# A change to a kernel

A Trainium2 kernel in Tile for eight cores. Each change is traced through the code before it is run; then its result is given, and at the end why.

## The inputs

From the reference program:

~~~python
kernel_name = 'mk_flamingo_gated_d1_seqx_r4_825e32'
~~~

The reference program's inputs, by name, type and shape, before any split over the cores:

~~~text
x: bfloat16 [4, 512, 512]
ctx_1024: bfloat16 [4, 512, 256]
g_xattn: bfloat16 [1]
g_ffn: bfloat16 [1]
L0_xattn_Wq: bfloat16 [128, 256]
L0_xattn_bq: bfloat16 [128]
L0_xattn_Wk: bfloat16 [128, 256]
L0_xattn_bk: bfloat16 [128]
L0_ffn_W_up: bfloat16 [2048, 512]
L0_ffn_W_gate: bfloat16 [2048, 512]
L0_ffn_W_down: bfloat16 [512, 2048]
~~~

## The kernel

This version passes the check below.

~~~python
import ml_dtypes
import numpy as np
import concourse.bass as bass
import concourse.tile as tile
from concourse import mybir
from concourse.libnrt import PhysicalAddress, get_dma_mask_from_physical, logical_to_physical_core_id
F32 = mybir.dt.float32
BF16 = mybir.dt.bfloat16
U16 = mybir.dt.uint16
ALU = mybir.AluOpType
ACT = mybir.ActivationFunctionType
AX = mybir.AxisListType
ET = mybir.EngineType
G8 = [list(range(8))]
NW = 2048 * 512
def input_shard_spec():
    b = ("core_a", "core_b")
    e = ("core_a", "core_b", "hbm")
    return {
        "x": (b, "hbm", None),
        "ctx_1024": (b, None, None),
        "L0_ffn_W_up": (e, None),
        "L0_ffn_W_gate": (e, None),
        "L0_ffn_W_down": (None, e),
    }
def kernel(tc, ins, outs):
    with (
        tc.sbuf_pool(name="sb", bufs=1) as sb,
        tc.psum_pool(name="ps", bufs=1) as pp,
        tc.manual_schedule(engines={ET.PE, ET.Activation, ET.DVE, ET.Pool, ET.SP}),
    ):
        _body(tc, ins, outs, sb, pp)
def _body(tc, ins, outs, sb, pp):
    nc = tc.nc
    V, S, PE = nc.vector, nc.scalar, nc.tensor
    out = outs[0][:, :, :].flatten_outer_dims()
    x_in = ins["x"][:, :, :].flatten_outer_dims()
    ctx_in = ins["ctx_1024"][:, :, :].flatten_outer_dims()
    def T(shape, dt, name):
        return sb.tile(shape, dt, name=name)
    def PB(k, shape, dt=F32):
        return pp.tile(shape, dt, name=f"bank{k}", tag=f"bank{k}")
    zw = T([128, 128], BF16, "zw")
    V.memset(zw[:], 0.0)
    ident = T([128, 128], BF16, "ident")
    V.memset(ident[:], 1.0)
    nc.gpsimd.affine_select(out=ident[:], in_=ident[:], compare_op=ALU.is_equal, fill=0.0, base=0, pattern=[[-1, 128]], channel_multiplier=1)
    wraw = T([128, 3, 1024], BF16, "wraw")
    xs = T([128, 2, 512], BF16, "xs")
    cs = T([128, 4, 256], BF16, "cs")
    wqk = T([128, 2, 256], BF16, "wqk")
    bqk = T([128, 2], BF16, "bqk")
    gg = T([128, 2], BF16, "gg")
    for k in range(2):
        nc.sync.dma_start(out=cs[:, 2 * k:2 * k + 2], in_=ctx_in[k * 256:(k + 1) * 256].rearrange("(t p) c -> p t c", p=128))
    nc.sync.dma_start(out=wqk[:, 1], in_=ins["L0_xattn_Wk"][:, :])
    nc.sync.dma_start(out=wqk[:, 0], in_=ins["L0_xattn_Wq"][:, :])
    nc.sync.dma_start(out=xs[:], in_=x_in.rearrange("(t p) d -> p t d", p=128))
    nc.sync.dma_start(out=wraw[:, 0].rearrange("p (j d) -> p j d", j=2), in_=ins["L0_ffn_W_up"][:, :].rearrange("(j p) d -> p j d", p=128))
    nc.gpsimd.dma_start(out=bqk[:, 1:2], in_=ins["L0_xattn_bk"][:].unsqueeze(1))
    nc.gpsimd.dma_start(out=gg[:, 0:1], in_=ins["g_xattn"][:].unsqueeze(0).to_broadcast([128, 1]))
    nc.gpsimd.dma_start(out=bqk[:, 0:1], in_=ins["L0_xattn_bq"][:].unsqueeze(1))
    nc.gpsimd.dma_start(out=gg[:, 1:2], in_=ins["g_ffn"][:].unsqueeze(0).to_broadcast([128, 1]))
    nc.sync.dma_start(out=wraw[:, 1].rearrange("p (j d) -> p j d", j=2), in_=ins["L0_ffn_W_gate"][:, :].rearrange("(j p) d -> p j d", p=128))
    nc.sync.dma_start(out=wraw[:, 2].rearrange("p (t e) -> p t e", t=4), in_=ins["L0_ffn_W_down"][:, :].rearrange("(t p) e -> p t e", p=128))
    S.preload_act_table_set("natural_log_exp_and_others")
    stat_all = T([128, 9, 2, 2], BF16, "stat_all")
    stat_d = T([128, 9, 2], BF16, "stat_d")
    w_all = [[T([128, 8, 4, 128], BF16, f"w_all{m}{j}") if m + j else None for j in range(2)] for m in range(2)]
    w_first = [T([128, 8, 256], BF16, f"w_first{c}") for c in range(2)]
    wd_all = [T([128, 8, 512], BF16, f"wd_all{j}") for j in range(2)]
    o_all = [T([128, 8, n], BF16, f"o_all{k}") for k, n in enumerate((256, 256, 256, 256))]
    with tc.collective(
        replica_groups=G8,
        shared_outs=[stat_all[:, 0:8], stat_d[:, 0:8], w_first[0][:], w_first[1][:]] + [w_all[m][j][:] for m in range(2) for j in range(2) if m + j] + [t[:] for t in wd_all] + [t[:] for t in o_all],
        sems=13,
    ) as cc:
        def bcast(k, dst, src, pat="R p f -> S p R f"):
            n = cc.remote_dma_broadcast_einops(dst, src, remote_sem=cc.sems[k], repeat=pat)
            cc.wait_inc(cc.sems[k], n, acquire=[dst])
        onesb = T([128, 128], BF16, "onesb")
        V.memset(onesb[:], 1.0)
        invd = T([128, 128], BF16, "invd")
        V.memset(invd[:], 1.0 / 512)
        unit = T([128, 128], BF16, "unit")
        V.memset(unit[:], 1.0 / NW)
        eps_hi = 1e-8 * NW / 128
        eps_hi, eps_lo = float(np.float32(eps_hi).astype(ml_dtypes.bfloat16)), eps_hi - float(np.float32(eps_hi).astype(ml_dtypes.bfloat16))
        V.memset(stat_all[:, 8, 0], eps_hi)
        V.memset(stat_all[:, 8, 1], eps_lo)
        V.memset(stat_d[:, 8, 0:1], eps_hi)
        V.memset(stat_d[:, 8, 1:2], eps_lo)
        two = T([128, 2], BF16, "two")
        V.memset(two[:, 0:1], 2.0)
        V.memset(two[:, 1:2], -1.0)
        pst = T([128, 2], F32, "pst")
        pair = T([128, 2, 2], BF16, "pair")
        pair_d = T([128, 2], BF16, "pair_d")
        c192 = T([128, 1], F32, "c192")
        V.memset(c192[:], 192.0)
        eps = T([128, 1], F32, "eps")
        V.memset(eps[:], 1e-5)
        wmp = PB(1, [128, 128])
        def warm(n, o=wmp[:]):
            for _ in range(n):
                PE.matmul(o, zw[:], zw[:], start=True, stop=True)
        warm(19)
        cT = T([128, 2, 512], BF16, "cT")
        pc = [PB(3, [128, 512], BF16), PB(4, [128, 512], BF16)]
        for t in range(4):
            for c in range(2):
                PE.transpose(pc[c][:, t * 128:(t + 1) * 128], cs[:, t, c * 128:(c + 1) * 128], ident[:])
        wqkT = T([128, 2, 2, 128], BF16, "wqkT")
        pw = [PB(2, [128, 2, 128], BF16), PB(7, [128, 2, 128], BF16)]
        for m in (1, 0):
            for c in range(2):
                PE.transpose(pw[m][:, c], wqk[:, m, c * 128:(c + 1) * 128], ident[:])
        pxt = PB(0, [128, 4, 256], BF16)
        def xtrans(j, src, dst):
            for t in range(2):
                PE.transpose(dst[:, j, t * 128:(t + 1) * 128], src[:, t, j * 128:(j + 1) * 128], ident[:])
        S.copy(cT[:, 0], pc[0][:])
        V.tensor_copy(cT[:, 1], pc[1][:])
        S.copy(wqkT[:, 1], pw[1][:])
        V.tensor_copy(wqkT[:, 0], pw[0][:])
        bqf = T([128, 2], F32, "bqf")
        xT = T([128, 4, 256], BF16, "xT")
        xhT = T([128, 4, 258], BF16, "xhT")
        nc.gpsimd.memset(xhT[:, :, 256:258], 1.0)
        tg = T([128, 2], F32, "tg")
        def tanh_exp(k):
            S.activation(out=tg[:, k:k + 1], in_=gg[:, k:k + 1], func=ACT.Exp, scale=2.0)
        def tanh_steps(k):
            g = tg[:, k:k + 1]
            V.tensor_scalar(out=g, in0=g, scalar1=1.0, scalar2=None, op0=ALU.add)
            yield
            V.reciprocal(g, g)
            yield
            V.tensor_scalar(out=g, in0=g, scalar1=-2.0, scalar2=1.0, op0=ALU.mult, op1=ALU.add)
            yield
        tanh_exp(0)
        tanh0 = tanh_steps(0)
        warm(6)
        B = [5, 6, 3, 4]
        Bt = [1, 5, 6, 3]
        qkT = T([128, 2, 512], BF16, "qkT")
        pq = [[PB(B[2 - 2 * m + n], [128, 256]) for n in range(2)] for m in range(2)]
        for m in (1, 0):
            for n in range(2):
                for c in range(2):
                    PE.matmul(pq[m][n][:], wqkT[:, m, c], cT[:, c, n * 256:(n + 1) * 256], start=(c == 0), stop=(c == 1))
        for j in range(4):
            xtrans(j, xs, pxt)
        st6 = T([128, 2, 6], F32, "st6")
        mv = T([128, 2, 2], F32, "mv")
        R1 = T([128, 2], F32, "R1")
        xh = T([128, 2, 512], BF16, "xh")
        wabs = T([128, 3, 1024], U16, "wabs")
        wTp = [None] * 3
        def w_abs(m, lo):
            V.tensor_scalar(out=wabs[:, m, lo:], in0=wraw[:, m, lo:].bitcast(U16), scalar1=0x7FFF, scalar2=None, op0=ALU.bitwise_and)
        def w_transpose(m, bank, js=(0, 1)):
            if 0 in js:
                wTp[m] = PB(bank, [128, 1024], BF16)
            for j in js:
                for t in range(4):
                    if m < 2:
                        src = wraw[:, m].rearrange("p (j d) -> p j d", j=2)[:, j, t * 128:(t + 1) * 128]
                    else:
                        src = wraw[:, 2].rearrange("p (t e) -> p t e", t=4)[:, t, j * 128:(j + 1) * 128]
                    PE.transpose(wTp[m][:, (j * 4 + t) * 128:(j * 4 + t + 1) * 128], src, ident[:])
        misc = PB(7, [128, 512])
        def w_sum(m):
            ops = []
            for k in range(8):
                a = wabs[:, m, k * 128:(k + 1) * 128].bitcast(BF16)
                if m == 0 and k < 4:
                    ops += [(wraw[:, m, k * 128:(k + 1) * 128], two[:, 1:2]), (a, two[:, 0:1])]
                else:
                    ops.append((a, onesb[:, 0:1]))
            for k, (a, b) in enumerate(ops):
                PE.matmul(misc[:, m:m + 1], a, b, start=(k == 0), stop=(k == len(ops) - 1))
        def qk_evac(m, n, eng):
            o, b = qkT[:, m, n * 256:(n + 1) * 256], bqf[:, m:m + 1]
            if eng is V:
                V.tensor_scalar(out=o, in0=pq[m][n][:], scalar1=b, scalar2=None, op0=ALU.add)
            else:
                S.activation(out=o, in_=pq[m][n][:], func=ACT.Identity, bias=b)
        for m in (1, 0):
            nc.gpsimd.tensor_copy(bqf[:, m:m + 1], bqk[:, m:m + 1])
        nc.gpsimd.tensor_scalar(out=wabs[:, 0, 0:512].bitcast(BF16), in0=wraw[:, 0, 0:512], scalar1=0.0, scalar2=None, op0=ALU.max)
        w_transpose(0, 2)
        V.bn_stats(out=st6[:, 0], in_=xs[:, 0])
        next(tanh0)
        V.bn_stats(out=st6[:, 1], in_=xs[:, 1])
        next(tanh0)
        qk_evac(1, 0, S)
        qk_evac(1, 1, V)
        qk_evac(0, 0, S)
        for t in range(2):
            V.bn_aggr(out=mv[:, t], in_=st6[:, t])
        next(tanh0)
        S.activation(out=R1[:], in_=mv[:, :, 1], func=ACT.Ln, bias=eps[:])
        S.activation(out=R1[:], in_=R1[:], func=ACT.Exp, scale=-0.5)
        qk_evac(0, 1, S)
        S.copy(xT[:], pxt[:])
        w_abs(0, 512)
        w_abs(1, 0)
        pe = [None] * 4
        pt = [None] * 4
        pS = [None] * 4
        PT = T([128, 4, 4, 128], BF16, "PT")
        nmx = T([128, 4], BF16, "nmx")
        w = T([128, 4], F32, "w")
        y = T([128, 4, 256], BF16, "y")
        def energy(i):
            pe[i] = PB(B[i], [128, 512])
            PE.matmul(pe[i][:], qkT[:, 0, i * 128:(i + 1) * 128], qkT[:, 1], start=True, stop=True)
        def rowmax(i):
            with nc.allow_low_precision("the shift of a softmax"):
                V.tensor_reduce(out=nmx[:, i:i + 1], in_=pe[i][:], axis=AX.X, op=ALU.max, negate=True)
        def energy_t(i):
            pt[i] = PB(Bt[i], [128, 4, 128])
            for j in range(4):
                PE.matmul(pt[i][:, j], qkT[:, 1, j * 128:(j + 1) * 128], qkT[:, 0, i * 128:(i + 1) * 128], start=(j == 0), stop=False)
        def shift(i):
            PE.matmul(pt[i][:], nmx[:, i:i + 1].to_broadcast([128, 128]), ident[:].unsqueeze(1).to_broadcast([128, 4, 128]), start=False, stop=True)
        def expo(i):
            S.activation(out=PT[:, i].rearrange("p a b -> p (a b)"), in_=pt[i][:].rearrange("p a b -> p (a b)"), func=ACT.Exp)
        def xmix(i):
            pS[i] = PB(Bt[i], [128, 258])
            for j in range(4):
                PE.matmul(pS[i][:, 0:257], PT[:, i, j], xhT[:, j, 0:257], start=(j == 0), stop=(j == 3))
        def recip(i):
            V.reciprocal(w[:, i:i + 1], pS[i][:, 256:257])
        def mixed(i):
            V.scalar_tensor_tensor(out=y[:, i], in0=pS[i][:, 0:256], scalar=w[:, i:i + 1], in1=xT[:, i], op0=ALU.mult, op1=ALU.add)
        scl = T([128, 4], F32, "scl")
        inv = T([128, 4], F32, "inv")
        qa = [T([128, 512], BF16, f"qa{k}") for k in range(6)]
        qw = [T([128, 512], BF16, f"qw{k}") for k in range(6)]
        def q_round(m, j, eng, lo=0, hi=512):
            k = m * 2 + j
            src = wTp[m][:, j * 512 + lo:j * 512 + hi]
            if eng is V:
                V.tensor_scalar(out=qa[k][:, lo:hi], in0=src, scalar1=inv[:, m:m + 1], scalar2=192.0, op0=ALU.mult, op1=ALU.add)
            else:
                S.activation(out=qa[k][:, lo:hi], in_=src, func=ACT.Identity, scale=inv[:, m:m + 1], bias=c192[:])
        def q_clip(m, j, lo=0, hi=512):
            k = m * 2 + j
            V.tensor_scalar(out=qa[k][:, lo:hi], in0=qa[k][:, lo:hi], scalar1=193.0, scalar2=191.0, op0=ALU.min, op1=ALU.max)
        def q_send(m, j, lo=0, hi=512):
            k = m * 2 + j
            V.tensor_scalar(out=qw[k][:, lo:hi], in0=qa[k][:, lo:hi], scalar1=192.0, scalar2=None, op0=ALU.subtract)
            if k == 0:
                c = lo // 256
                bcast(2 + 10 * c, w_first[c][:], qw[k][:, lo:hi])
            else:
                dst = wd_all[j][:] if m == 2 else w_all[m][j][:].rearrange("p r t e -> p r (t e)")
                bcast(2 + k, dst, qw[k][:])
        pxh = PB(0, [128, 4, 256], BF16)
        def split(hi, lo, src):
            with nc.allow_low_precision("the two halves of one number"):
                V.tensor_copy(hi, src)
                yield
                V.tensor_tensor(out=lo, in0=src, in1=hi, op=ALU.subtract)
                yield
        energy(0)
        energy(1)
        energy_t(0)
        w_sum(1)
        w_sum(0)
        rowmax(0)
        def norm_rows(t, eng):
            eng.tensor_scalar(out=xh[:, t], in0=xs[:, t], scalar1=mv[:, t, 0:1], scalar2=R1[:, t:t + 1], op0=ALU.subtract, op1=ALU.mult)
        norm_rows(0, V)
        norm_rows(1, nc.gpsimd)
        hi_lo = split(pair[:, 0], pair[:, 1], misc[:, 0:2])
        next(hi_lo)
        shift(0)
        expo(0)
        energy(2)
        for t in range(2):
            for j in range(4):
                PE.transpose(pxh[:, j, t * 128:(t + 1) * 128], xh[:, t, j * 128:(j + 1) * 128], ident[:])
            if t == 0:
                energy(3)
        S.activation(out=xhT[:, :, 0:256], in_=pxh[:], func=ACT.Identity, scale=tg[:, 0:1])
        energy_t(1)
        rowmax(1)
        next(hi_lo)
        bcast(0, stat_all[:, 0:8], pair[:], "R p h f -> S p R h f")
        shift(1)
        expo(1)
        energy_t(2)
        PE.matmul(misc[:, 8:44], unit[:], stat_all[:].rearrange("p r h f -> p (r h f)"), start=True, stop=True)
        rowmax(2)
        shift(2)
        expo(2)
        energy_t(3)
        rowmax(3)
        V.tensor_reduce(out=scl[:, 0:2], in_=misc[:, 8:44].rearrange("p (a f) -> p f a", f=2), axis=AX.X, op=ALU.add)
        V.reciprocal(inv[:, 0:2], scl[:, 0:2])
        shift(3)
        expo(3)
        for c in range(2):
            q_round(0, 0, V, c * 256, c * 256 + 256)
        xmix(0)
        for c in range(2):
            q_clip(0, 0, c * 256, c * 256 + 256)
        for c in range(2):
            q_send(0, 0, c * 256, c * 256 + 256)
            if c == 0:
                recip(0)
        xmix(1)
        def wd_abs(h):
            S.activation(out=wabs[:, 2, h * 512:h * 512 + 512].bitcast(BF16), in_=wraw[:, 2, h * 512:h * 512 + 512], func=ACT.Abs, accum_out=pst[:, h:h + 1])
        wd_abs(0)
        mixed(0)
        recip(1)
        s1 = T([128, 256], BF16, "s1")
        S.activation(out=s1[:], in_=pS[1][:, 0:256], func=ACT.Copy, scale=w[:, 1:2])
        nc.gpsimd.tensor_tensor(out=y[:, 1], in0=s1[:], in1=xT[:, 1], op=ALU.add)
        xmix(2)
        pS3 = [PB(4, [128, 128]), PB(Bt[3], [128, 130])]
        for c in (1, 0):
            n = 128 + c
            for j in range(4):
                PE.matmul(pS3[c][:, 0:n], PT[:, 3, j], xhT[:, j, c * 128:c * 128 + n], start=(j == 0), stop=(j == 3))
        recip(2)
        w_transpose(1, 0, (0,))
        q_round(1, 0, S)
        mixed(2)
        pM = misc[:, 256:512]
        for n, i in enumerate((0, 2, 1)):
            PE.matmul(pM, invd[:], y[:, i], start=(n == 0), stop=False)
        V.reciprocal(w[:, 3:4], pS3[1][:, 128:129])
        for c in (1, 0):
            o = slice(c * 128, c * 128 + 128)
            V.scalar_tensor_tensor(out=y[:, 3, o], in0=pS3[c][:, 0:128], scalar=w[:, 3:4], in1=xT[:, 3, o], op0=ALU.mult, op1=ALU.add)
        PE.matmul(pM, invd[:], y[:, 3], start=False, stop=True)
        ph = PB(Bt[3], [128, 2, 512], BF16)
        for i in range(4):
            for t in range(2):
                PE.transpose(ph[:, t, i * 128:(i + 1) * 128], y[:, i, t * 128:(t + 1) * 128], ident[:])
        hT = T([128, 4, 256], BF16, "hT")
        sq = T([128, 4, 256], BF16, "sq")
        x2 = T([128, 2, 512], BF16, "x2")
        w_transpose(1, 0, (1,))
        q_clip(1, 0)
        def center(i):
            V.tensor_tensor(out=hT[:, i], in0=y[:, i], in1=pM, op=ALU.subtract)
            S.activation(out=sq[:, i], in_=hT[:, i], func=ACT.Square)
        center(0)
        q_send(1, 0)
        for i in range(1, 4):
            center(i)
        wd_abs(1)
        q_round(0, 1, V)
        q_clip(0, 1)
        V.tensor_tensor(out=sq[:, 0:2], in0=sq[:, 0:2], in1=sq[:, 2:4], op=ALU.add)
        q_send(0, 1)
        V.tensor_tensor(out=pst[:, 0:1], in0=pst[:, 0:1], in1=pst[:, 1:2], op=ALU.add)
        for _ in split(pair_d[:, 0:1], pair_d[:, 1:2], pst[:, 0:1]):
            pass
        bcast(1, stat_d[:, 0:8], pair_d[:])
        q_round(1, 1, V)
        q_clip(1, 1)
        q_send(1, 1)
        tanh_exp(1)
        for t in range(2):
            S.copy(x2[:, t], ph[:, t])
        def wtile(m, j, r, t):
            if m + j:
                return w_all[m][j][:, r, t]
            return w_first[t // 2][:, r, (t % 2) * 128:(t % 2 + 1) * 128]
        def proj(m, j, r2, bank):
            b = PB(bank, [128, 2, 256])
            for u in range(2):
                for t in range(4):
                    PE.matmul(b[:, u], wtile(m, j, r2 * 2 + u, t), hT[:, t], start=(t == 0), stop=(t == 3))
            return b
        ups = [PB(Bt[r2], [128, 2, 256]) for r2 in range(3)]
        def up0(r2, ts):
            for t in ts:
                for u in range(2):
                    PE.matmul(ups[r2][:, u], wtile(0, 0, r2 * 2 + u, t), hT[:, t], start=(t + u == 0), stop=(t == 3 and u == 1))
        for ts in ((0,), (1,), (2, 3)):
            for r2 in range(3):
                up0(r2, ts)
            if ts == (0,):
                w_transpose(2, 4)
        pv = PB(7, [128, 512])
        for j in range(2):
            PE.matmul(pv[:, 0:256], invd[:], sq[:, j], start=(j == 0), stop=(j == 1))
        ups.append(proj(0, 0, 3, Bt[3]))
        xx = T([128, 2, 128], F32, "xx")
        R = T([128, 256], F32, "R")
        Rl = T([128, 2], F32, "Rl")
        S.activation(out=R[:], in_=pv[:, 0:256], func=ACT.Ln, bias=eps[:])
        S.activation(out=R[:], in_=R[:], func=ACT.Exp, scale=-0.5)
        S.preload_act_table_set("silu_and_others")
        hid = T([128, 2, 8, 256], BF16, "hid")
        def flat(a):
            return a.rearrange("p a b -> p (a b)")
        def upscale(pu):
            su = sb.tile([128, 2, 256], F32, name="su", tag="su", bufs=3)
            V.tensor_tensor(out=su[:], in0=pu[:], in1=R[:].unsqueeze(1).to_broadcast([128, 2, 256]), op=ALU.mult)
            sl = sb.tile([128, 512], F32, name="sl", tag="sl", bufs=4)
            S.activation(out=sl[:], in_=flat(su[:]), func=ACT.Silu, scale=scl[:, 0:1])
            return sl
        def gated(j, r2, sl, pg):
            V.tensor_tensor(out=flat(hid[:, j, r2 * 2:r2 * 2 + 2]), in0=sl[:], in1=flat(pg[:]), op=ALU.mult)
        sls = [upscale(u) for u in ups[:3]]
        gs = [proj(1, 0, 0, 2)]
        PE.matmul(pv[:, 272:290], unit[:], stat_d[:].rearrange("p r h -> p (r h)"), start=True, stop=True)
        gated(0, 0, sls[0], gs[0])
        for t in range(2):
            V.tensor_tensor_reduce(out=xx[:, t], in0=R[:, t * 128:(t + 1) * 128], in1=ident[:], scale=1.0, scalar=0.0, op0=ALU.mult, op1=ALU.add, accum_out=Rl[:, t:t + 1])
        V.tensor_reduce(out=scl[:, 2:3], in_=pv[:, 272:290].unsqueeze(1), axis=AX.X, op=ALU.add)
        sls.append(upscale(ups[3]))
        V.reciprocal(inv[:, 2:3], scl[:, 2:3])
        gs.append(proj(1, 0, 1, 0))
        gated(0, 1, sls[1], gs[1])
        q_round(2, 0, V)
        gs.append(proj(1, 0, 2, 1))
        q_clip(2, 0)
        gated(0, 2, sls[2], gs[2])
        q_send(2, 0)
        gs.append(proj(1, 0, 3, 5))
        pu = [proj(0, 1, 0, 6)]
        q_round(2, 1, V)
        gated(0, 3, sls[3], gs[3])
        q_clip(2, 1)
        sl = [upscale(pu[0])]
        q_send(2, 1)
        pu.append(proj(0, 1, 1, 3))
        for _ in tanh_steps(1):
            pass
        cf = T([128, 2], F32, "cf")
        V.tensor_scalar(out=cf[:], in0=Rl[:], scalar1=scl[:, 1:2], scalar2=scl[:, 2:3], op0=ALU.mult, op1=ALU.mult)
        V.tensor_scalar(out=cf[:], in0=cf[:], scalar1=tg[:, 1:2], scalar2=None, op0=ALU.mult)
        sl.append(upscale(pu[1]))
        pg = [proj(1, 1, 0, 2)]
        gated(1, 0, sl[0], pg[0])
        pg.append(proj(1, 1, 1, 0))
        gated(1, 1, sl[1], pg[1])
        for r2, a in ((2, 1), (3, 5)):
            pu.append(proj(0, 1, r2, a))
            sl.append(upscale(pu[r2]))
        for r2, a in ((2, 4), (3, 6)):
            pg.append(proj(1, 1, r2, a))
            gated(1, r2, sl[r2], pg[r2])
        om = T([128, 2, 512], BF16, "om")
        pieces = [(0, 0, 256), (0, 256, 512), (1, 0, 256), (1, 256, 512)]
        for k, (t, lo, hi) in enumerate(pieces):
            po = PB([3, 2, 0, 1][k], [128, hi - lo])
            for j in range(2):
                for r in range(8):
                    PE.matmul(po[:], hid[:, j, r, t * 128:(t + 1) * 128], wd_all[j][:, r, lo:hi], start=(j == 0 and r == 0), stop=(j == 1 and r == 7))
            V.scalar_tensor_tensor(out=om[:, t, lo:hi], in0=po[:], scalar=cf[:, t:t + 1], in1=x2[:, t, lo:hi], op0=ALU.mult, op1=ALU.add)
        outv = out.rearrange("(r t p) d -> t p r d", r=8, t=2)
        for arm in tc.SwitchCoreId([ET.Pool, ET.SP], n=256):
            rank = arm.logical % 8
            phys = [logical_to_physical_core_id(arm.logical - rank + r, arm.node_id_4, trn_type="TRN2") for r in range(8)]
            dst = PhysicalAddress.from_phys(phys[0])
            mask = [get_dma_mask_from_physical(p, phys[0]) for p in phys]
            total = sum(bin(m).count("1") for m in mask[1:])
            for k, (t, lo, hi) in enumerate(pieces):
                if rank:
                    cc.remote_dma(
                        o_all[k][:, rank],
                        om[:, t, lo:hi],
                        remote_sem=cc.sems[8 + k],
                        pid=dst.pnc,
                        routing_id=dst.rid,
                        dma_engine_mask=mask[rank],
                    )
                else:
                    nc.sync.dma_start(out=outv[t][:, 0, lo:hi], in_=om[:, t, lo:hi])
                    cc.wait_inc(cc.sems[8 + k], total, acquire=[o_all[k][:]])
                    nc.sync.dma_start(out=outv[t][:, 1:8, lo:hi], in_=o_all[k][:, 1:8])
~~~

## The check

Each version is built for the chip and then run in the instruction-level simulator with its race detector on. The run must end, and the outputs must be finite and agree with the reference within bounds. A version can fail by a data race, a semaphore race, a deadlock, NaN or inf, wrong values, a read of memory that it has not written, or a refusal by the build. The simulator fills memory that was never written with NaN and refuses most reads of bytes that still belong to an earlier tile. Tile gives a tile its slot at its first write; tiles of one tag take their slots in the order in which the code first writes them, while other ready work may be reordered; a deadlock over slots is found when the kernel is built. The race detector takes semaphore waits and drains, with what follows from them, as order. Queue order serves between TensorE's matmuls and transposes, except in the row-tile case below; on another engine it does not order a compute instruction's write after an earlier compute instruction's read, whatever the distance. It also counts as data races, when nothing orders them, two engines on one PSUM bank and 32-partition quadrant, reads included; two matmuls from different row tiles of one tiling mode into one bank and quadrant; and two Pool instructions in which different Q7 cores both read or both write the same 16 partitions, the cores being counted from each operand's start partition. A wait on an engine's compute instruction covers its earlier compute instructions. Most reads of SBUF or PSUM bytes last written under another tensor's name are refused, padding included.

## Change 1, to the kernel above

~~~diff
--- before.py
+++ after.py
@@ -274,22 +274,21 @@
         def norm_rows(t, eng):
             eng.tensor_scalar(out=xh[:, t], in0=xs[:, t], scalar1=mv[:, t, 0:1], scalar2=R1[:, t:t + 1], op0=ALU.subtract, op1=ALU.mult)
         norm_rows(0, V)
-        norm_rows(1, nc.gpsimd)
         hi_lo = split(pair[:, 0], pair[:, 1], misc[:, 0:2])
         next(hi_lo)
+        norm_rows(1, V)
+        next(hi_lo)
+        bcast(0, stat_all[:, 0:8], pair[:], "R p h f -> S p R h f")
         shift(0)
         expo(0)
         energy(2)
+        energy(3)
         for t in range(2):
             for j in range(4):
                 PE.transpose(pxh[:, j, t * 128:(t + 1) * 128], xh[:, t, j * 128:(j + 1) * 128], ident[:])
-            if t == 0:
-                energy(3)
         S.activation(out=xhT[:, :, 0:256], in_=pxh[:], func=ACT.Identity, scale=tg[:, 0:1])
         energy_t(1)
         rowmax(1)
-        next(hi_lo)
-        bcast(0, stat_all[:, 0:8], pair[:], "R p h f -> S p R h f")
         shift(1)
         expo(1)
         energy_t(2)
@@ -346,7 +345,6 @@
         hT = T([128, 4, 256], BF16, "hT")
         sq = T([128, 4, 256], BF16, "sq")
         x2 = T([128, 2, 512], BF16, "x2")
-        w_transpose(1, 0, (1,))
         q_clip(1, 0)
         def center(i):
             V.tensor_tensor(out=hT[:, i], in0=y[:, i], in1=pM, op=ALU.subtract)
@@ -389,6 +387,7 @@
             for r2 in range(3):
                 up0(r2, ts)
             if ts == (0,):
+                w_transpose(1, 0, (1,))
                 w_transpose(2, 4)
         pv = PB(7, [128, 512])
         for j in range(2):
~~~

### Trace

1. Hunks in order.
 - a: `norm_rows(1, nc.gpsimd)` becomes `norm_rows(1, V)`, between the two `next(hi_lo)`. It touches xs, mv, R1, xh[:, 1].
 - b: the second `next(hi_lo)` and `bcast(0, ...)` move ahead of `shift(0)`. They touch misc (bank 7), pair, stat_all, `cc.sems[0]`.
 - c: `energy(3)` moves ahead of all xh transposes. It touches bank 4 and qkT.
 - d: `w_transpose(1, 0, (1,))` leaves its place before `q_clip(1, 0)`. It touches bank 0, columns 512..1023 of wTp[1].
 - e: the same call returns inside the up0 loop, in the branch `if ts == (0,)`, before `w_transpose(2, 4)`.

2. Hunk a: is the new operand set legal on the Vector engine? in0 is xs in SBUF; the scalars mv[:, t, 0:1] and R1[:, t:t + 1] are both F32 [128, 1], so they share a dtype as the Trainium skill's page on DVE scalar operands requires. `norm_rows(0, V)` has the identical form. xs comes from its DMA, mv from `bn_aggr` and R1 from the Ln/Exp pair, all written earlier in the code. xh[:, 1] is read by the transposes at t == 1, after the write in program order. Does a wait depend on the removed Pool instruction? Pool's next work on these data is the add into y[:, 1], which reads s1 and xT and not xh. Closed.

3. Hunk b: does pair exist in full before the broadcast? The generator yields after `V.tensor_copy(hi, src)` and again after `V.tensor_tensor(out=lo, in0=src, in1=hi, ...)`. The two `next` calls therefore write pair[:, 0] and then pair[:, 1], and only then does `bcast` read pair[:]. The subtract has one PSUM input, misc, and one SBUF input, pair[:, 0], which is legal.
 misc[:, 0:2] was written by `w_sum(1)` and `w_sum(0)` earlier. The next TensorE write to bank 7 is `misc[:, 8:44]`, after the broadcast, and it is a tracked dependence. stat_all[:, 0:8] still has only that matmul as its reader, and semaphore 0 still has one broadcast and one `wait_inc`. Closed.

4. Hunk c: does `energy(3)` find bank 4 free? The previous bank 4 tile is pq[0][1] (B[2 - 0 + 1] = B[3] = 4), read by `qk_evac(0, 1, S)`, earlier in the code. Bank 3 for energy(2) is pq[0][0], read by `qk_evac(0, 0, S)`. Neither evacuation waits on the xh transposes. The transposes write pxh in bank 0, which energy(3) does not touch. Later, pt[3] takes bank 3 after `rowmax(2)` and pS3[0] takes bank 4 after `rowmax(3)`; both stay in the same order. No cycle arises.

5. Hunks d and e: who writes wTp[1][:, 512:1024] before its first read? `w_transpose(1, 0, (0,))` sets `wTp[m] = PB(bank, [128, 1024], BF16)` and loops only j = 0, t = 0..3. The column starts are 0, 128, 256, 384, so columns 0..511 are written, bytes 0..1023 of bank 0.
 With j = 1 the starts are 512, 640, 768, 896, bytes 1024..2047. Those four transposes now stand in the up0 loop.

6. Does a reader stand earlier? `q_round(1, 0, S)` has k = 2 and reads `wTp[m][:, j * 512 + lo:j * 512 + hi]` = columns 0..511: written. `q_round(1, 1, V)` reads columns 512..1023. It stands after `bcast(1, stat_d[:, 0:8], pair_d[:])` and before `tanh_exp(1)`, whereas the up0 loop follows the definitions of wtile and proj. In program order the read precedes the write.
 Dependencies follow the code's order: the later transposes become a write after this read, so they are held until it is done. The read is never held for them, and `tc.manual_schedule` names all five engines. No wait goes from the read to a later writer, so this is not a deadlock and not an unordered pair.

7. What do bytes 1024..2047 of bank 0 hold at that read? The preceding bank 0 tile is pxh, [128, 4, 256] BF16 = 2048 bytes per partition, fully written by the eight xh transposes; before it pxt had the same size. The upper half of the slot was last written as pxh, while the read is under wTp[1]. The j = 0 transposes have even counts on aligned words, so they do not spill past byte 1023. The check refuses this VectorE read of bytes last written under another tensor's name, so the run stops there.
 Were it tolerated, qw[3] would carry transposed xh data quantised as gate weights; that is later than the refusal.

8. Remaining place: `w_transpose(2, 4)` after the moved call uses bank 4, whose last tile pS3[0] is read before hT exists. `proj(1, 0, 1, 0)` reuses bank 0 after the moved transposes. Neither adds an earlier fault.

9. Weighing: hunks a, b and c close. Hunks d and e leave `q_round(1, 1, V)` reading the second half of wTp[1] before any write to it, on every schedule that keeps dependencies. The forecast is a refused read of bytes that still belong to pxh.

Verdict before the run: it reads memory that it has not written, or goes out of bounds (chance of passing: 2 in 100).

### Result

The version read memory that it had not written, or went out of bounds.

~~~text
concourse.bass_interp.WorkerFailure: Worker process crashed during simulation: 1 (exit code 1), 2 (exit code 1), 3 (exit code 1), 4 (exit code 1), 5 (exit code 1), 6 (exit code 1), 7 (exit code 1), 8 (exit code 1)
Worker 1 raised RuntimeError: Attempt to read data for psum tensor bank0_412 (id: 27) accessed memory that's potentially conflicting with
- bank0_290 (line 42, id: 13)
(The other workers' errors are in this exception's `raised`, and on stderr.)
~~~

## Why change 1 failed

Another version passed the same check. Against the failing version:

~~~diff
--- before.py
+++ after.py
@@ -362,9 +362,6 @@
         for _ in split(pair_d[:, 0:1], pair_d[:, 1:2], pst[:, 0:1]):
             pass
         bcast(1, stat_d[:, 0:8], pair_d[:])
-        q_round(1, 1, V)
-        q_clip(1, 1)
-        q_send(1, 1)
         tanh_exp(1)
         for t in range(2):
             S.copy(x2[:, t], ph[:, t])
@@ -389,6 +386,9 @@
             if ts == (0,):
                 w_transpose(1, 0, (1,))
                 w_transpose(2, 4)
+        q_round(1, 1, V)
+        q_clip(1, 1)
+        q_send(1, 1)
         pv = PB(7, [128, 512])
         for j in range(2):
             PE.matmul(pv[:, 0:256], invd[:], sq[:, j], start=(j == 0), stop=(j == 1))
~~~

`q_round(1, 1, V)` reads `wTp[m][:, j * 512 + lo:j * 512 + hi]` with m = 1, j = 1: columns 512 to 1023, bytes 1024 to 2047 of bank 0. The failing version writes only columns 0 to 511 before that, through `w_transpose(1, 0, (0,))`. The j = 1 transposes now stand inside the up0 loop, after the read in program order, so they become a later write that follows the read, and nothing makes the read wait for them.

Bank 0's previous tile is `pxh`, [128, 4, 256] BF16, 2048 bytes, fully written by the xh transposes. Half of those bytes therefore still belong to it. The message names two bank0 tensors, bank0_412 read against bank0_290; likely these are `wTp[1]` and an earlier bank 0 tile, `pxh` by the code.

The deciding rule is the check's: most reads of SBUF or PSUM bytes last written under another tensor's name are refused, and this VectorE read is one of them. The repair removes the three lines `q_round(1, 1, V)`, `q_clip(1, 1)`, `q_send(1, 1)` and puts them back after the up0 loop, behind the write. That is a cure, since the read then depends on the transposes. On a chip the same order would quantise xh data as gate weights and broadcast them: wrong values (not run).

The trace in hindsight. The forecast was right. Steps 5 to 7 decided it: j = 0 covers columns 0 to 511, the read takes 512 to 1023, and the rest of bank 0 still belongs to `pxh`. Recounted, 1024 columns at 2 bytes are 2048 bytes, and the column starts 512, 640, 768, 896 hold. The result settles that the checker refuses the read rather than letting it through. Step 8's check of banks 4 and 0 found no second fault, and the passing version keeps both of those calls. Hunks a, b and c of the change also remain in the version that passed.

To carry over. When the call that fills part of a tile is moved later, list every reader of that part and confirm each still follows it in program order; in straight code like this, Tile by itself makes a read wait for a write only if that write comes earlier in the code.
